# Expert stage of the GAT + MoE kernel: half-layer semaphores, bias add split over two engines, last step one expert later, gate kept in its own tile

A Trainium2 kernel in raw Bass, reviewed for correctness before it was run.

## The reference

~~~python
import numpy as np
import jax
import jax.numpy as jnp
def _softmax(x, axis=-1):
    return jax.nn.softmax(x, axis=axis)
def _gelu(x):
    return jax.nn.gelu(x, approximate=True)
def _silu(x):
    return jax.nn.silu(x)
def _sigmoid(x):
    return jax.nn.sigmoid(x)
def _layernorm(x, axis=-1, eps=1e-05):
    m = jnp.mean(x, axis=axis, keepdims=True)
    v = jnp.var(x, axis=axis, keepdims=True)
    return (x - m) / jnp.sqrt(v + eps)
def _scatter_add(tgt, idx, src, axis=0):
    return tgt.at[idx].add(src)
def _segment_sum(src, seg, n):
    return jax.ops.segment_sum(src, seg, n)
kernel_name = 'mk_adj_ffn_d1_adj_r2_55b7b3'
def setup_inputs(seed: int=0):
    np.random.seed(seed)
    _w = jnp.asarray
    def _rec_inputs():
        import jax
        import jax.numpy as jnp
        _gk = jax.random.key(seed)
        x = 7.22e-05 + 1 * jax.random.normal(jax.random.fold_in(_gk, 1), (1354, 512), jnp.float32)
        _a = jax.random.bernoulli(jax.random.fold_in(_gk, 2), 0.0014771, (1354, 1354))
        _a = jnp.logical_or(_a, jnp.swapaxes(_a, -1, -2))
        _a = jnp.logical_or(_a, jnp.eye(1354, dtype=bool))
        adj = _a.astype(jnp.int32)
        return (x, adj)
    x, adj = _rec_inputs()
    def _L0_gnn_setup():
        import jax, jax.numpy as jnp
        import numpy as np
        N = 4096
        F_IN = 512
        F_OUT = 512
        ALPHA = 0.2
        NEG_INF = -9000000000000000.0
        key = jax.random.key(seed)
        k0, k1, k2, k3, k4 = jax.random.split(key, 5)
        input = jax.random.normal(k0, (N, F_IN), dtype=jnp.float32)
        W = jax.random.normal(k1, (F_IN, F_OUT), dtype=jnp.float32) * np.sqrt(2.0 / (F_IN + F_OUT)).astype(np.float32)
        a1 = jax.random.normal(k2, (F_OUT, 1), dtype=jnp.float32) * 0.05
        a2 = jax.random.normal(k3, (F_OUT, 1), dtype=jnp.float32) * 0.05
        adj = jax.random.randint(k4, (N, N), 0, 2, dtype=jnp.int32)
        return {'input': input, 'adj': adj, 'W': W, 'a1': a1, 'a2': a2}
    _L0_gnn_all = _L0_gnn_setup()
    _L0_gnn_in = {k: v for k, v in _L0_gnn_all.items() if k in ('W', 'a1', 'a2')}
    del _L0_gnn_all
    def _L0_ffn_setup():
        import jax, jax.numpy as jnp
        import numpy as np
        key = jax.random.key(seed)
        ks = jax.random.split(key, 5)
        B, T, D, E = (4, 1024, 512, 8)
        inputs = jax.random.normal(ks[0], (B, T, D), dtype=jnp.float32)
        Wr = jax.random.normal(ks[1], (D, E), dtype=jnp.float32) * 0.02
        br = jnp.zeros((E,), dtype=jnp.float32)
        W1 = jax.random.normal(ks[2], (E, D, D), dtype=jnp.float32) * 0.02
        b1 = jnp.zeros((E, D), dtype=jnp.float32)
        W2 = jax.random.normal(ks[3], (E, D, D), dtype=jnp.float32) * 0.02
        b2 = jnp.zeros((E, D), dtype=jnp.float32)
        return {'inputs': inputs, 'Wr': Wr, 'br': br, 'W1': W1, 'b1': b1, 'W2': W2, 'b2': b2}
    _L0_ffn_all = _L0_ffn_setup()
    _L0_ffn_in = {k: v for k, v in _L0_ffn_all.items() if k in ('Wr', 'br', 'W1', 'b1', 'W2', 'b2')}
    del _L0_ffn_all
    return {'x': x, 'adj': adj, 'L0_gnn_W': _L0_gnn_in['W'], 'L0_gnn_a1': _L0_gnn_in['a1'], 'L0_gnn_a2': _L0_gnn_in['a2'], 'L0_ffn_Wr': _L0_ffn_in['Wr'], 'L0_ffn_br': _L0_ffn_in['br'], 'L0_ffn_W1': _L0_ffn_in['W1'], 'L0_ffn_b1': _L0_ffn_in['b1'], 'L0_ffn_W2': _L0_ffn_in['W2'], 'L0_ffn_b2': _L0_ffn_in['b2']}
def reference(x, adj, L0_gnn_W, L0_gnn_a1, L0_gnn_a2, L0_ffn_Wr, L0_ffn_br, L0_ffn_W1, L0_ffn_b1, L0_ffn_W2, L0_ffn_b2):
    import jax
    import jax.numpy as jnp
    def _L0_gnn_ref(input, adj, W, a1, a2):
        import jax, jax.numpy as jnp
        import numpy as np
        N = 4096
        F_IN = 512
        F_OUT = 512
        ALPHA = 0.2
        NEG_INF = -9000000000000000.0
        h = input @ W
        f1 = h @ a1
        f2 = h @ a2
        e = jax.nn.leaky_relu(f1 + f2.T, negative_slope=ALPHA)
        neg = jnp.asarray(NEG_INF, dtype=e.dtype)
        scores = jnp.where(adj > 0, e, neg)
        attention = jax.nn.softmax(scores, axis=1)
        h_prime = attention @ h
        return jax.nn.relu(h_prime)
    def _L0_ffn_ref(inputs, Wr, br, W1, b1, W2, b2):
        import jax, jax.numpy as jnp
        import numpy as np
        B, T, D = inputs.shape
        E = Wr.shape[1]
        x = inputs.reshape(B * T, D)
        N = x.shape[0]
        C = N // E
        logits = x @ Wr + br
        probs = jax.nn.softmax(logits, axis=-1)
        gate = jnp.max(probs, axis=-1, keepdims=True)
        idx = jnp.argmax(probs, axis=-1)
        mask = jax.nn.one_hot(idx, E, dtype=jnp.float32)
        pos = (jnp.cumsum(mask, axis=0) * mask).astype(jnp.int32)
        mask = mask * (pos < C).astype(jnp.float32)
        mask_flat = jnp.sum(mask, axis=-1, keepdims=True)
        gate = gate * mask_flat
        combine = (gate * mask_flat * jax.nn.one_hot(idx, E, dtype=jnp.float32))[..., None] * jax.nn.one_hot(pos, C, dtype=jnp.float32)
        dispatch = combine
        expert_in = jnp.einsum('nd,nec->ecd', x, dispatch)
        h = jax.nn.relu(jnp.einsum('ecd,edf->ecf', expert_in, W1) + b1[:, None, :])
        eo = jnp.einsum('ecf,efd->ecd', h, W2) + b2[:, None, :]
        out = jnp.einsum('ecd,nec->nd', eo, combine)
        return out.reshape(B, T, D)
    x = x + _L0_gnn_ref(_layernorm(x, axis=-1), adj, L0_gnn_W, L0_gnn_a1, L0_gnn_a2)
    x = x + _L0_ffn_ref(_layernorm(x, axis=-1)[None], L0_ffn_Wr, L0_ffn_br, L0_ffn_W1, L0_ffn_b1, L0_ffn_W2, L0_ffn_b2)[0]
    return x
_drawn_inputs = setup_inputs
def setup_inputs(seed=0):
    import zlib
    import numpy as np
    out = dict(_drawn_inputs(seed))
    spreads = {'L0_ffn_br': (0.0, 0.517), 'L0_ffn_b1': (0.0, 0.8), 'L0_ffn_b2': (0.0, 0.41)}
    factors = {'L0_ffn_Wr': 2.811, 'L0_ffn_W1': 8.0, 'L0_ffn_W2': 5.857}
    for name, (base, spread) in spreads.items():
        noise = np.random.default_rng([zlib.crc32(name.encode()), seed]).standard_normal(out[name].shape)
        drawn = base * np.exp(spread * noise) if base else spread * noise
        out[name] = jnp.asarray(drawn.astype(out[name].dtype))
    for name, factor in factors.items():
        out[name] = (out[name] * factor).astype(out[name].dtype)
    return out
~~~

## The kernel before

This version passed the check below.

Parts that the change does not touch are left out, as marked.

~~~python
from contextlib import ExitStack
import concourse.bass as bass
from concourse import mybir
ALU = mybir.AluOpType
ACT = mybir.ActivationFunctionType
AX = mybir.AxisListType
F32 = mybir.dt.float32
F32R = mybir.dt.float32r
BF16 = mybir.dt.bfloat16
I32 = mybir.dt.int32
U32 = mybir.dt.uint32
P = 128
MASKED = -9e15
SLOPE = 0.2
EPS = 1e-5
LEAST = -3.0e38
def gat_moe(nc, x, adj, W, a1, a2, Wr, br, W1, b1, W2, b2, out):
    N, D = x.shape
    E = Wr.shape[1]
    KC = D // P
    NT = (N + P - 1) // P
    TAIL = N - (NT - 1) * P
    CAP = N // E - 1
    CAP2 = CAP - P
    SLOTS = E * CAP
    ROW = D + 2
    NOWHERE = 5000
    H0 = D // 2
    WC = D + 2
    BANKS3 = (0, 4, 8, NT)
    assert D == 512 and E == 8 and P < CAP <= 2 * P and NT == 11 and TAIL < P
    x1_d = nc.dram_tensor("x1_rows", [N, D], F32).ap()
    disp = nc.dram_tensor("dispatched", [SLOTS + N, ROW], F32).ap()
# ... lines 34 to 37 left out
    with ExitStack() as ctx:
        def sb(name, shape, dt=F32):
            return ctx.enter_context(nc.sbuf_tensor(name, shape, dt))
        def sem(name):
            return ctx.enter_context(nc.semaphore(name))
# ... lines 43 to 80 left out
        rstd2 = sb("rstd2", [P, 1])
        f1 = sb("f1", [P, NT])
        f2_c = sb("f2_c", [P, 1])
        f2 = sb("f2", [P, NT])
# ... lines 85 to 116 left out
        disp_o = score2[:, 0:2 * ROW].rearrange("p (j n) -> p j n", j=2)
        dispatched = (disp_s, disp_o)
        gx_t = [prob[:, i, 0:KC * CAP].rearrange("p (c n) -> p c n", c=KC) for i in range(2)]
        hid = [adj_s[:, i, 0:KC * CAP].bitcast(F32).rearrange("p (c n) -> p c n", c=KC) for i in range(2)]
        eo_t = [adj_s[:, i, KC * CAP:2 * KC * CAP].bitcast(F32).rearrange("p (c n) -> p c n", c=KC)
                for i in range(2)]
        x1_g = w_raw[:, :, :].rearrange("p (i j) n -> p i j n", i=2)
        fin = vecs[:, :, :].rearrange("p (i j) n -> p i j n", i=2)
        emp = sb("emp", [P, 2])
        tokf = sb("tokf", [P, 2])
        dest = sb("dest", [P, 2, 2], U32)
        src = sb("src", [P, 2, 2], U32)
        banks = [ctx.enter_context(nc.psum_tensor(f"bank{i}", [P, 512], F32)) for i in range(8)]
        xt_ps = (banks[0], banks[1])
        h_ps = ((banks[2], banks[3]), (banks[4], banks[5]))
# ... lines 132 to 134 left out
        x2_ps, logit_ps, pos_ps = banks[6], banks[7], banks[0]
        gx_ps, hid_ps, eo_ps, y_ps = ((banks[0], banks[1]), (banks[2], banks[3]),
                                      (banks[4], banks[5]), (banks[6], banks[7]))
        s_x = [sem("s_x_even"), sem("s_x_odd")]
# ... lines 139 to 141 left out
        s_w1 = [sem("s_w1_0"), sem("s_w1_1")]
        s_w2 = [sem("s_w2_0"), sem("s_w2_1")]
        s_const, s_fill, s_held = sem("s_const"), sem("s_fill"), sem("s_held")
        s_stat, s_mv, s_ve, s_rstd, s_xn = (sem(n) for n in ("s_stat", "s_mv", "s_ve", "s_rstd", "s_xn"))
# ... lines 146 to 163 left out
            sem(n) for n in ("s_lg", "s_nmax", "s_pe8", "s_top", "s_idx", "s_idxf", "s_onehot"))
        s_zinv, s_gate, s_gx = sem("s_zinv"), sem("s_gate"), sem("s_gx")
        s_post, s_count, s_pos, s_fits, s_place, s_dist, s_slotf, s_slotg, s_slot = (
            sem(n) for n in ("s_post", "s_count", "s_pos", "s_fits", "s_place", "s_dist", "s_slotf", "s_slotg", "s_slot"))
        s_scat = [sem("s_scat0"), sem("s_scat1")]
        s_in = [sem("s_in0"), sem("s_in1")]
        s_gt, s_gxt, s_hid, s_hidv, s_eo, s_eov, s_y, s_fin = (
            sem(n) for n in ("s_gt", "s_gxt", "s_hid", "s_hidv", "s_eo", "s_eov", "s_y", "s_fin"))
        s_emp, s_tok, s_dest = sem("s_emp"), sem("s_tok"), sem("s_dest")
        s_x1g = [sem("s_x1g0"), sem("s_x1g1")]
        s_end = [sem("s_end0"), sem("s_end1")]
        def landed(t, par, each=16):
            return (t - par) * (each // 2) + each
        def after(eng, sem_, t, lag):
            if not isinstance(t, int) or t >= lag:
                eng.wait_ge(sem_, t - (lag - 1))
        def hold(eng, sem_, value):
            eng.wait_ge(sem_, value)
            eng.sem_inc(s_held, 1)
        def sweep(eng, step, lag, ahead, n, first=2, start=None):
            last = (n - 1 - ahead) // 2 * 2
            for i in range(-ahead if start is None else start, first):
                step(i, i % 2)
            with eng.Fori(first // 2, last // 2) as pair:
                step(pair * 2, 0)
                step(pair * 2 + 1, 1)
            for i in range(last, n + lag):
                step(i, i % 2)
        block = ctx.enter_context(nc.Block())
        @block.sync
        def _(sp):
            def load_x(t, par):
                if not there(t):
                    return
                R = rows(t)
                if not isinstance(t, int) or t >= 2:
                    hold(sp, s_x[par], landed(t, par) - 16)
                if isinstance(t, int):
                    sp.dma_start(x_all[0:R, t, :], x[t * P:t * P + R, :]).then_inc(s_x[par], 16)
                else:
                    sp.dma_start(x_all[:, t, :], x[bass.ds(t * P, P), :]).then_inc(s_x[par], 16)
            sweep(sp, load_x, 0, 0, NT)
            sp.dma_start(wr_s[:, :, :], Wr.rearrange("(c p) e -> p c e", p=P)).then_inc(s_small, 16)
            sp.dma_start(br_b[:, :], br.partition_broadcast(P)).then_inc(s_small, 16)
            def load_adj(t, par):
                if not there(t):
                    return
                R = rows(t)
                after(sp, s_fmax, t, 2)
                if isinstance(t, int):
                    sp.dma_start(adj_s[0:R, par, :], adj[t * P:t * P + R, :]).then_inc(s_adj[par], 16)
                else:
                    sp.dma_start(adj_s[:, par, :], adj[bass.ds(t * P, P), :]).then_inc(s_adj[par], 16)
            def store_x1(t, par):
                if not there(t):
                    return
                R = rows(t)
                hold(sp, s_x1, t + 1)
                if not isinstance(t, int) or t >= 2:
                    hold(sp, s_out[par], landed(t, par, 32) - 32)
                for d in (out, x1_d):
                    sp.dma_start(d[bass.ds(t * P, R), :], x_all[0:R, t, :]).then_inc(s_out[par], 16)
            def load_expert(e, par):
                if isinstance(e, int):
                    v1, v2 = W1[e, :, :], W2[e, :, :]
                else:
                    v1 = W1[bass.ds(e, 1), :, :].rearrange("a k n -> (a k) n")
                    v2 = W2[bass.ds(e, 1), :, :].rearrange("a k n -> (a k) n")
                after(sp, s_hid, e, 2)
                sp.dma_start(w1_s[:, par, :, :], v1.rearrange("(c p) n -> p c n", p=P)).then_inc(s_w1[par], 16)
                after(sp, s_eo, e, 2)
                sp.dma_start(w2_s[:, par, :, :], v2.rearrange("(c p) n -> p c n", p=P)).then_inc(s_w2[par], 16)
            load_adj(0, 0)
            load_adj(1, 1)
            sp.wait_ge(s_fill, 3)
            ZP = SLOTS // 12
            sp.dma_start(disp[0:SLOTS, :].rearrange("(p j) n -> p j n", p=ZP),
                         zeros[0:ZP, :].unsqueeze(1).broadcast_to([ZP, 12, ROW])).then_inc(s_zero, 16)
            def tile(t, par):
                if there(t + 2) and not (isinstance(t, int) and t < 0):
                    load_adj(t + 2, par)
                store_x1(t - 1, 1 - par)
# ... lines 246 to 248 left out
            load_expert(1, 1)
            with sp.Fori(1, 8 // 2) as pair:
                t = pair * 2
                tile(t, 0)
                tile(t + 1, 1)
            for t in range(8, NT + 1):
                tile(t, t % 2)
            def load_rows(e, par):
                after(sp, s_fin, e, 2)
                base = e * CAP
                d = dispatched[par]
                sp.dma_start(d[:, 0, :], disp[bass.ds(base, P), :]).then_inc(s_in[par], 16)
                sp.dma_start(d[0:CAP2, 1, :], disp[bass.ds(base + P, CAP2), :]).then_inc(s_in[par], 16)
            sp.wait_ge(s_scat[0], landed(10, 0))
            sp.wait_ge(s_scat[1], landed(9, 1))
            def expert(e, par):
                if not isinstance(e, int) or e >= 2:
                    load_expert(e, par)
                load_rows(e, par)
            sweep(sp, expert, 0, 0, E)
            sp.wait_ge(s_end[0], 32 * (E // 2))
            sp.wait_ge(s_end[1], 32 * (E // 2))
        @block.gpsimd
        def _(pool):
            pool.memset(ident[:, :], 0.0).then_inc(s_fill, 1)
            pool.memset(upto[:, :], 1.0).then_inc(s_fill, 1)
            pool.memset(zeros[:, :], 0.0).then_inc(s_fill, 1)
            pool.memset(half[:, :], -0.5).then_inc(s_const, 1)
            pool.wait_ge(s_fill, 2)
            pool.affine_select(out=ident[:, :], in_=ident[:, :], compare_op=ALU.not_equal, fill=1.0,
                               base=0, pattern=[[-1, P]], channel_multiplier=1).then_inc(s_const, 1)
            pool.affine_select(out=upto[:, :], in_=upto[:, :], compare_op=ALU.is_ge, fill=0.0,
# ... lines 281 to 292 left out
            def power(t, par):
                if not there(t):
                    return
                R = rows(t)
                pool.wait_ge(s_ve, t + 1)
                after(pool, s_xn, t, 2)
                pool.tensor_tensor(rstd[0:R, par, :], ve[0:R, par, :], half[0:R, :], ALU.pow).then_inc(s_rstd, 1)
            sweep(pool, power, 0, 0, NT)
            def residual(t, par):
                R = rows(t)
                pool.wait_ge(s_relu, t + 1)
                pool.tensor_tensor(x_all[0:R, t, :], x_all[0:R, t, :], relu_s[0:R, :], ALU.add).then_inc(s_x1, 1)
            def power2(t, par):
                R = rows(t)
                pool.wait_ge(s_ve2, t + 1)
                pool.tensor_tensor(rstd2[0:R, :], ve2[0:R, :], half[0:R, :], ALU.pow).then_inc(s_rstd2, 1)
            def place_rows(t, par):
                R = rows(t)
                hold(pool, s_pos, t + 1)
                pool.tensor_scalar(fits[0:R, :], pos[0:R, par, :], float(CAP), None, ALU.is_le).then_inc(s_fits, 1)
                pool.tensor_scalar(place[0:R, :], idxf[0:R, par, :], float(CAP), pos[0:R, par, :], ALU.mult,
                                   ALU.add).then_inc(s_place, 1)
                dump = dump1[0:R, bass.ds(t, 1)]
                hold(pool, s_place, t + 1)
                pool.tensor_tensor(place_d[0:R, :], place[0:R, :], dump, ALU.subtract).then_inc(s_dist, 1)
                hold(pool, s_dist, t + 1)
                pool.tensor_tensor(slot_f[0:R, :], place_d[0:R, :], fits[0:R, :], ALU.mult).then_inc(s_slotf, 1)
                hold(pool, s_slotf, t + 1)
                pool.tensor_tensor(slot_g[0:R, :], slot_f[0:R, :], dump, ALU.add).then_inc(s_slotg, 1)
                hold(pool, s_slotg, t + 1)
                if not isinstance(t, int) or t >= 2:
                    hold(pool, s_scat[par], landed(t, par) - 16)
                pool.tensor_scalar(slot[0:R, par, :], slot_g[0:R, :], -1.0, None, ALU.add).then_inc(s_slot, 1)
            def scatter(t, par):
                R = rows(t)
                pool.wait_ge(s_gx, t + 1)
                hold(pool, s_slot, t + 1)
                pool.indirect_dma_start(disp, bass.IndirectOffsetOnAxis(ap=slot[0:R, par, :], axis=0),
                                        row_s[0:R, par, :], None).then_inc(s_scat[par], 16)
            def tile(t, par):
# ... lines 333 to 339 left out
            pool.wait_ge(s_const, 10)
            sweep(pool, tile, 3, 2, NT, first=4, start=1)
            def gather_x1(e, par):
                hold(pool, s_dest, e + 1)
                for j, R in ((0, P), (1, CAP2)):
                    pool.indirect_dma_start(x1_g[0:R, par, j, :], None, x1_d,
                                            bass.IndirectOffsetOnAxis(ap=src[0:R, par, j:j + 1], axis=0)
                                            ).then_inc(s_x1g[par], 16)
            def scatter_out(e, par):
                hold(pool, s_fin, e + 1)
                for j, R in ((0, P), (1, CAP2)):
                    pool.indirect_dma_start(out, bass.IndirectOffsetOnAxis(ap=dest[0:R, par, j:j + 1], axis=0),
                                            fin[0:R, par, j, :], None, bounds_check=N - 1, oob_is_err=False
                                            ).then_inc(s_end[par], 16)
            pool.wait_ge(s_out[0], landed(10, 0, 32))
            pool.wait_ge(s_out[1], landed(9, 1, 32))
            def expert(e, par):
                if there(e, E):
                    scatter_out(e, par)
                if there(e + 1, E):
                    gather_x1(e + 1, 1 - par)
            sweep(pool, expert, 0, 1, E)
        @block.scalar
        def _(act):
            act.dma_start(w_raw[:, :, :], W.rearrange("(c p) n -> p c n", p=P)).then_inc(s_w, 16)
            act.dma_start(a1_b[:, :], a1.rearrange("n o -> (n o)").partition_broadcast(P)).then_inc(s_a, 16)
            act.dma_start(a2_b[:, :], a2.rearrange("n o -> (n o)").partition_broadcast(P)).then_inc(s_a, 16)
            act.wait_ge(s_w, 16)
            act.activation(w_hi[:, :, 0:H0], w_raw[:, :, 0:H0], ACT.Copy).then_inc(s_whi, 1)
            act.activation(w_hi[:, :, H0 + 2:WC], w_raw[:, :, H0:D], ACT.Copy).then_inc(s_whi, 1)
            def x_high(t, par):
                R = rows(t)
# ... lines 372 to 375 left out
            def h_high(t, par):
                R = rows(t)
# ... lines 378 to 381 left out
            def tile1(t, par):
                if there(t + 1):
                    x_high(t + 1, 1 - par)
                if there(t):
                    h_high(t, par)
                if isinstance(t, int) and t == -1:
                    act.wait_ge(s_wa2t, 1)
                    act.activation(wa2_b[:, :], row_ps[0][:, :], ACT.Copy).then_inc(s_wa2b, 1)
            sweep(act, tile1, 0, 1, NT)
            act.wait_ge(s_wlo, 3)
            act.dma_start(b_rows[:, 0, :], b1.rearrange("e (c p) -> (e c) p", p=P)).then_inc(s_bias, 16)
# ... lines 393 to 397 left out
            act.wait_ge(s_bt, 1)
            act.activation(b_cols[:, :, :], row_ps[2][:, 0:2 * E * KC].rearrange("p (j n) -> p j n", j=2),
                           ACT.Copy).then_inc(s_bc, 1)
            def relu_out(t, par):
                R = rows(t)
# ... lines 403 to 407 left out
            def p_high(t, par, b):
                R = rows(t)
# ... lines 410 to 419 left out
            def low_slope(t, par):
                R = rows(t)
                act.wait_ge(s_off, 2 * (t + 1))
                act.activation(score2[0:R, :], score[0:R, :], ACT.Identity, scale=SLOPE, bias=off_b[0:R, :]
                               ).then_inc(s_low, 1)
            def exps(t, par):
                R = rows(t)
# ... lines 427 to 431 left out
            def x2_copy(t, par):
                R = rows(t)
# ... lines 434 to 436 left out
            def exp8(t, par):
                R = rows(t)
                act.wait_ge(s_nmax, t + 1)
                act.activation(pe8[0:R, :], logit[0:R, :], ACT.Exp, bias=nmax[0:R, :],
                               accum_out=zsum[0:R, :]).then_inc(s_pe8, 1)
            def gated(t, par):
                R = rows(t)
# ... lines 444 to 462 left out
                if there(t + 1):
                    p_high(t + 1, 1 - par, 2)
            act.wait_ge(s_zero, 16)
            sweep(act, tile2, 2, 2, NT, first=4)
            def gx_copy(e, par):
                act.wait_ge(s_gt, e + 1)
                after(act, s_hid, e, 2)
                for j in range(2):
                    ins = act.activation(gx_t[par][:, 2 * j:2 * j + 2, :],
                                         gx_ps[j][:, 0:2 * CAP].rearrange("p (c n) -> p c n", c=2), ACT.Copy)
                ins.then_inc(s_gxt, 1)
            def hid_relu(e, par):
                after(act, s_eo, e, 2)
                act.wait_ge(s_hid, e + 1)
                for c in range(KC):
                    ins = act.activation(hid[par][:, c, :], hid_ps[c // 2][:, (c % 2) * CAP:(c % 2 + 1) * CAP],
                                         ACT.Relu, bias=b_cols[:, 0, bass.ds(e * KC + c, 1)])
                ins.then_inc(s_hidv, 1)
            act.wait_ge(s_bc, 1)
            def expert(e, par):
                if there(e, E):
                    hid_relu(e, par)
                if there(e + 1, E):
                    gx_copy(e + 1, 1 - par)
            sweep(act, expert, 0, 1, E)
        @block.vector
        def _(dve):
            def stats(t, par):
                R = rows(t)
                dve.wait_ge(s_x[par], landed(t, par))
                dve.bn_stats(stat[0:R, :], x_all[0:R, t, :]).then_inc(s_stat, 1)
                hold(dve, s_stat, t + 1)
                dve.bn_aggr(mv[0:R, par, :], stat[0:R, :]).then_inc(s_mv, 1)
                dve.wait_ge(s_mv, t + 1)
                after(dve, s_rstd, t, 2)
                dve.tensor_scalar(ve[0:R, par, :], mv[0:R, par, 1:2], EPS, None, ALU.add).then_inc(s_ve, 1)
            def normal(t, par):
                R = rows(t)
# ... lines 501 to 503 left out
                dve.tensor_scalar(xn[0:R, par, :], x_all[0:R, t, :], mv[0:R, par, 0:1], rstd[0:R, par, :],
                                  ALU.subtract, ALU.mult).then_inc(s_xn, 1)
            def x_low(t, par):
                R = rows(t)
# ... lines 508 to 511 left out
            def dot_f2(t, par):
                R = rows(t)
                dve.wait_ge(s_xn, t + 1)
                if isinstance(t, int) and t == 0:
                    dve.wait_ge(s_wa2b, 1)
                after(dve, s_f2c, t, 1)
                dve.tensor_tensor_reduce(junk[0:R, :], xn[0:R, par, :], wa2_b[0:R, :], 1.0, 0.0, ALU.mult,
                                         ALU.add, f2_c[0:R, :]).then_inc(s_f2, 1)
                dve.wait_ge(s_f2, t + 1)
                dve.tensor_copy(f2[0:R, bass.ds(t, 1)], f2_c[0:R, :]).then_inc(s_f2c, 1)
            def h_low(t, par):
                R = rows(t)
                dve.wait_ge(s_hhi, t + 1)
                for j in range(2):
                    dve.tensor_tensor(h_lo[0:R, t, j * H0:(j + 1) * H0], h_ps[par][j][0:R, 0:H0],
                                      h_hi[0:R, t, j * H0:(j + 1) * H0].bitcast(F32), ALU.subtract)
                dve.tensor_copy(f1[0:R, bass.ds(t, 1)], h_ps[par][0][0:R, H0:H0 + 1]).then_inc(s_hlo, 1)
            def weights1():
                dve.wait_ge(s_w, 16)
                dve.wait_ge(s_a, 32)
                for n, (j, c) in enumerate([(1, c) for c in range(KC)] + [(0, c) for c in range(KC)]):
                    if n:
                        dve.wait_ge(s_wa, n)
                    ab = (a1_b, a2_b)[j]
                    dve.tensor_tensor_reduce(junk[:, :], w_raw[:, c, :], ab[:, :], 1.0, 0.0, ALU.mult,
                                             ALU.add, wa[:, j, c:c + 1]).then_inc(s_wa, 1)
                dve.wait_ge(s_whi, 2)
                dve.tensor_tensor(w_lo[:, :, 0:H0], w_raw[:, :, 0:H0], w_hi[:, :, 0:H0].bitcast(F32),
# ... lines 540 to 561 left out
            def penalty(t, par):
                R = rows(t)
                dve.wait_ge(s_adj[par], landed(t, par))
                dve.tensor_scalar(adj_s[0:R, par, :].bitcast(F32), adj_s[0:R, par, :], 0.0, MASKED,
                                  ALU.is_le, ALU.mult).then_inc(s_pen, 1)
            def scores(t, par):
                R = rows(t)
# ... lines 569 to 573 left out
            def offsets(t, par):
                R = rows(t)
                f1t = f1[0:R, bass.ds(t, 1)]
                dve.wait_ge(s_fmax, t + 1)
                dve.tensor_tensor(zmax[0:R, :], fmax[0:R, :], f1t, ALU.add).then_inc(s_zmax, 1)
                dve.wait_ge(s_zmax, t + 1)
                dve.scalar_tensor_tensor(rmax[0:R, :], zmax[0:R, :], SLOPE, zmax[0:R, :], ALU.mult,
# ... lines 581 to 585 left out
            def argument(t, par):
                R = rows(t)
# ... lines 588 to 590 left out
            def sum_inverse(t, par):
                R = rows(t)
# ... lines 593 to 595 left out
            def p_low(t, par, b):
                R = rows(t)
# ... lines 598 to 609 left out
            def stats2(t, par):
                R = rows(t)
                dve.wait_ge(s_x1, t + 1)
                dve.bn_stats(stat2[0:R, :], x_all[0:R, t, :]).then_inc(s_stat2, 1)
            def variance2(t, par):
                R = rows(t)
                hold(dve, s_stat2, t + 1)
                dve.bn_aggr(mv2[0:R, :], stat2[0:R, :]).then_inc(s_mv2, 1)
                dve.wait_ge(s_mv2, t + 1)
                dve.tensor_scalar(ve2[0:R, :], mv2[0:R, 1:2], EPS, None, ALU.add).then_inc(s_ve2, 1)
            def normal2(t, par):
                R = rows(t)
                dve.wait_ge(s_rstd2, t + 1)
                after(dve, s_gx, t, 2)
                dve.tensor_scalar(xn2[0:R, par, :], x_all[0:R, t, :], mv2[0:R, 0:1], rstd2[0:R, :],
                                  ALU.subtract, ALU.mult).then_inc(s_xn2, 1)
            def route(t, par):
                R = rows(t)
                dve.wait_ge(s_logit, t + 1)
                dve.tensor_tensor(logit[0:R, :], logit_ps[0:R, 0:E], br_b[0:R, :], ALU.add).then_inc(s_lg, 1)
                dve.wait_ge(s_lg, t + 1)
                dve.tensor_reduce(nmax[0:R, :], logit[0:R, :], AX.X, ALU.max, negate=True).then_inc(s_nmax, 1)
            def choose(t, par):
                R = rows(t)
                after(dve, s_place, t, 2)
                if not isinstance(t, int) or t >= 2:
                    hold(dve, s_scat[par], landed(t, par) - 16)
                hold(dve, s_pe8, t + 1)
                dve.max(top8[0:R, :], pe8[0:R, :]).then_inc(s_top, 1)
                dve.reciprocal(zinv[0:R, :], zsum[0:R, :]).then_inc(s_zinv, 1)
                hold(dve, s_top, t + 1)
                dve.max_index(idx8[0:R, :], top8[0:R, :], pe8[0:R, :]).then_inc(s_idx, 1)
                dve.wait_ge(s_zinv, t + 1)
                dve.tensor_tensor(row_s[0:R, par, D:D + 1], top8[0:R, 0:1], zinv[0:R, :], ALU.mult)
                dve.tensor_copy(row_s[0:R, par, D + 1:D + 2], token1[0:R, bass.ds(t, 1)]).then_inc(s_gate, 1)
                dve.wait_ge(s_idx, t + 1)
                dve.tensor_copy(idxf[0:R, par, :], idx8[0:R, 0:1]).then_inc(s_idxf, 1)
# ... lines 647 to 649 left out
            def positions(t, par):
                R = rows(t)
# ... lines 652 to 654 left out
                dve.tensor_tensor_reduce(junk8[0:R, :], pos_ps[0:R, 0:E], onehot[0:R, par, :], 1.0, 0.0,
                                         ALU.mult, ALU.add, pos[0:R, par, :]).then_inc(s_pos, 1)
                dve.tensor_tensor(counts[0:R, :], counts[0:R, :], onehot[0:R, par, :], ALU.add).then_inc(s_count, 1)
            def tile2(t, par):
                if there(t):
# ... lines 660 to 672 left out
                if there(t + 2):
                    offsets(t + 2, par)
                if there(t + 1):
                    p_low(t + 1, 1 - par, 1)
                if there(t - 1):
                    normal2(t - 1, 1 - par)
                if there(t - 3):
                    positions(t - 3, 1 - par)
                if there(t - 2):
                    route(t - 2, par)
                if there(t + 2):
                    argument(t + 2, par)
                if there(t - 2):
                    choose(t - 2, par)
            dve.wait_ge(s_f2b, 3)
            dve.wait_ge(s_const, 10)
            dve.wait_ge(s_small, 32)
            sweep(dve, tile2, 3, 2, NT, first=4)
            def tokens(e, par):
                dve.wait_ge(s_in[par], landed(e, par, 32))
                d = dispatched[par]
                if not isinstance(e, int) or e >= 2:
                    dve.wait_ge(s_end[par], landed(e, par, 32) - 32)
                for j, R in ((0, P), (1, CAP2)):
                    ins = dve.tensor_scalar(emp[0:R, j:j + 1], d[0:R, j, D + 1:D + 2], 1.0, float(NOWHERE),
                                            ALU.is_lt, ALU.mult)
                    dve.tensor_scalar(tokf[0:R, j:j + 1], d[0:R, j, D + 1:D + 2], 1.0, -1.0,
                                      ALU.max, ALU.add)
                    ins = dve.tensor_scalar(src[0:R, par, j:j + 1], d[0:R, j, D + 1:D + 2], 1.0, -1.0,
                                            ALU.max, ALU.add)
                ins.then_inc(s_tok, 1)
                dve.wait_ge(s_tok, e + 1)
                for j, R in ((0, P), (1, CAP2)):
                    ins = dve.tensor_tensor(dest[0:R, par, j:j + 1], emp[0:R, j:j + 1], tokf[0:R, j:j + 1], ALU.add)
                ins.then_inc(s_dest, 1)
            def eo_bias(e, par):
                dve.wait_ge(s_eo, e + 1)
                after(dve, s_y, e, 2)
                for c in range(KC):
                    ins = dve.tensor_scalar(eo_t[par][:, c, :], eo_ps[c // 2][:, (c % 2) * CAP:(c % 2 + 1) * CAP],
                                            b_cols[:, 1, bass.ds(e * KC + c, 1)], None, ALU.add)
                ins.then_inc(s_eov, 1)
            def final(e, par):
                dve.wait_ge(s_y, e + 1)
                dve.wait_ge(s_x1g[par], landed(e, par, 32))
                for j, R in ((0, P), (1, CAP2)):
                    ins = dve.scalar_tensor_tensor(fin[0:R, par, j, :], y_ps[j][0:R, :],
                                                   dispatched[par][0:R, j, D:D + 1], x1_g[0:R, par, j, :],
                                                   ALU.mult, ALU.add)
                ins.then_inc(s_fin, 1)
            def expert(e, par):
                if there(e, E):
                    eo_bias(e, par)
                    final(e, par)
                if there(e + 1, E):
                    tokens(e + 1, 1 - par)
            dve.wait_ge(s_bc, 1)
            sweep(dve, expert, 0, 1, E)
        @block.tensor
        def _(pe):
            pe.wait_ge(s_const, 2)
            def x_turn(t, par):
                R = rows(t)
                pe.wait_ge(s_xn, t + 1)
                after(pe, s_xlo, t, 2)
                for c in range(KC):
                    ins = pe.transpose(xt_ps[par][:, c * P:c * P + R], xn[0:R, par, c * P:(c + 1) * P],
                                       ident[0:R, 0:R])
                ins.then_inc(s_xt, 1)
            def h_product(t, par):
                R = rows(t)
# ... lines 744 to 752 left out
            def tile1(t, par):
                if there(t + 1):
                    x_turn(t + 1, 1 - par)
                if isinstance(t, int) and t == -1:
                    pe.wait_ge(s_wa, KC)
                    for c in range(KC):
                        ins = pe.matmul(row_ps[0][:, c * P:(c + 1) * P], wa[:, 1, c:c + 1].broadcast_to([P, P]),
                                        ident[:, :], start=True, stop=True)
                    ins.then_inc(s_wa2t, 1)
                    pe.wait_ge(s_wlo, 3)
                    pe.wait_ge(s_const, 5)
                if there(t):
                    h_product(t, par)
            sweep(pe, tile1, 0, 1, NT)
            pe.wait_ge(s_f2c, NT)
            pe.wait_ge(s_wa2b, 1)
            for b in range(3):
                for t in range(BANKS3[b], BANKS3[b + 1]):
                    R = rows(t)
                    o = (t - BANKS3[b]) * P
                    ins = pe.matmul(row_ps[b][:, o:o + R], f2[0:R, t:t + 1].broadcast_to([R, P]), ident[0:R, 0:R],
                                    start=True, stop=True)
                ins.then_inc(s_row, 1)
            pe.wait_ge(s_bias, 32)
            pe.wait_ge(s_f2b, 3)
            for j in range(2):
                ins = pe.transpose(row_ps[2][:, j * E * KC:(j + 1) * E * KC], b_rows[:, j, :],
                                   ident[0:E * KC, 0:E * KC])
            ins.then_inc(s_bt, 1)
            def p_turn(t, par, b):
                R = rows(t)
                pe.wait_ge(s_prob, t + 1)
                after(pe, s_plo[b], t, 1)
                for k in range(BANKS3[b], BANKS3[b + 1]):
                    K = rows(k)
# ... lines 788 to 790 left out
            def attend(t, par, b):
                R = rows(t)
# ... lines 793 to 795 left out
                for k in range(BANKS3[b], BANKS3[b + 1]):
                    K = rows(k)
# ... lines 798 to 802 left out
            def x2_turn(t, par):
                R = rows(t)
                pe.wait_ge(s_xn2, t + 1)
                after(pe, s_x2, t, 1)
                for c in range(KC):
                    ins = pe.transpose(x2_ps[:, c * P:c * P + R], xn2[0:R, par, c * P:(c + 1) * P],
                                       ident[0:R, 0:R])
                ins.then_inc(s_x2t, 1)
            def logits(t, par):
                R = rows(t)
# ... lines 813 to 818 left out
            def positions(t, par):
                R = rows(t)
# ... lines 821 to 824 left out
            def tile2(t, par):
# ... lines 826 to 835 left out
                if there(t - 3):
                    positions(t - 3, 1 - par)
                if there(t + 1):
                    p_turn(t + 1, 1 - par, 2)
# ... lines 840 to 846 left out
            pe.wait_ge(s_small, 32)
            sweep(pe, tile2, 3, 2, NT, first=4)
            def in_turn(e, par):
                pe.wait_ge(s_in[par], landed(e, par, 32))
                after(pe, s_gxt, e, 1)
                for c in range(KC):
                    o = (c % 2) * CAP
                    for j, R in ((0, P), (1, CAP2)):
                        ins = pe.transpose(gx_ps[c // 2][:, o + j * P:o + j * P + R],
                                           dispatched[par][0:R, j, c * P:(c + 1) * P], ident[0:R, 0:R])
                ins.then_inc(s_gt, 1)
            def layer(ps, w, v, f0=0, f1=KC):
                for f in range(f0, f1):
                    for c in range(KC):
                        ins = pe.matmul(ps[f // 2][:, (f % 2) * CAP:(f % 2 + 1) * CAP],
                                        w[:, c, f * P:(f + 1) * P], v[:, c, :], start=(c == 0), stop=(c == KC - 1))
                return ins
            def first_layer(e, par):
                pe.wait_ge(s_w1[par], landed(e, par))
                pe.wait_ge(s_gxt, e + 1)
                after(pe, s_hidv, e, 1)
                layer(hid_ps, w1_s[:, par, :, :], gx_t[par]).then_inc(s_hid, 1)
            def second_layer(e, par, half):
                if half == 0:
                    pe.wait_ge(s_w2[par], landed(e, par))
                    pe.wait_ge(s_hidv, e + 1)
                    after(pe, s_eov, e, 1)
                ins = layer(eo_ps, w2_s[:, par, :, :], hid[par], half * KC // 2, (half + 1) * KC // 2)
                if half == 1:
                    ins.then_inc(s_eo, 1)
            def out_turn(e, par):
                pe.wait_ge(s_eov, e + 1)
                after(pe, s_fin, e, 1)
                for j, R in ((0, P), (1, CAP2)):
                    for c in range(KC):
                        ins = pe.transpose(y_ps[j][0:R, c * P:(c + 1) * P], eo_t[par][:, c, j * P:j * P + R],
                                           ident[:, :])
                ins.then_inc(s_y, 1)
            def expert(e, par):
                if there(e, E):
                    first_layer(e, par)
                if there(e - 1, E):
                    out_turn(e - 1, 1 - par)
                if there(e, E):
                    second_layer(e, par, 0)
                if there(e + 1, E):
                    in_turn(e + 1, 1 - par)
                if there(e, E):
                    second_layer(e, par, 1)
            sweep(pe, expert, 1, 1, E)
_INS = ["x", "adj", "L0_gnn_W", "L0_gnn_a1", "L0_gnn_a2", "L0_ffn_Wr", "L0_ffn_br", "L0_ffn_W1",
        "L0_ffn_b1", "L0_ffn_W2", "L0_ffn_b2"]
def kernel(**inputs):
    import numpy as _np
    import concourse.bacc as _bacc
# ... lines 902 to 905 left out
    for name in _INS:
        a = _np.ascontiguousarray(inputs[name])
        arrays[f"in_{name}_dram"] = a
        args.append(nc.dram_tensor(f"in_{name}_dram", a.shape, _mybir.dt.from_np(a.dtype), kind="ExternalInput").ap())
    shape = inputs["x"].shape
    args.append(nc.dram_tensor("out_0_dram", shape, _mybir.dt.float32, kind="ExternalOutput").ap())
    gat_moe(nc, *args)
    r = _run(nc, [arrays], core_ids=[0])
    return r.results[0]["out_0_dram"]
~~~

## The change

The change overlaps more work in the loop over the eight experts. Each expert layer signals after every PSUM bank (two increments per expert on `s_hid`, `s_eo`, `s_y` and `s_fin`), so consumers can start on the first half. The second bias add is split between ScalarE (`eo_bias_low`) and VectorE (`eo_bias_high`), and `final` and `scatter_out` run one step later. The gate is copied into `gate_s`, so the dispatched rows can be reloaded once `in_turn` and `tokens` have read them. In the attention loop, VectorE's `positions` moves behind `route` and `argument`.

~~~diff
--- before.py
+++ after.py
@@ -121,8 +121,9 @@
         eo_t = [adj_s[:, i, KC * CAP:2 * KC * CAP].bitcast(F32).rearrange("p (c n) -> p c n", c=KC)
                 for i in range(2)]
         x1_g = w_raw[:, :, :].rearrange("p (i j) n -> p i j n", i=2)
         fin = vecs[:, :, :].rearrange("p (i j) n -> p i j n", i=2)
+        gate_s = sb("gate_s", [P, 2, 2])
         emp = sb("emp", [P, 2])
         tokf = sb("tokf", [P, 2])
         dest = sb("dest", [P, 2, 2], U32)
         src = sb("src", [P, 2, 2], U32)
@@ -166,18 +167,21 @@
         s_post, s_count, s_pos, s_fits, s_place, s_dist, s_slotf, s_slotg, s_slot = (
             sem(n) for n in ("s_post", "s_count", "s_pos", "s_fits", "s_place", "s_dist", "s_slotf", "s_slotg", "s_slot"))
         s_scat = [sem("s_scat0"), sem("s_scat1")]
         s_in = [sem("s_in0"), sem("s_in1")]
-        s_gt, s_gxt, s_hid, s_hidv, s_eo, s_eov, s_y, s_fin = (
-            sem(n) for n in ("s_gt", "s_gxt", "s_hid", "s_hidv", "s_eo", "s_eov", "s_y", "s_fin"))
+        s_gt, s_gxt, s_hidv, s_eol, s_eov = (sem(n) for n in ("s_gt", "s_gxt", "s_hidv", "s_eol", "s_eov"))
+        s_hid, s_eo, s_y, s_fin = (sem(n) for n in ("s_hid", "s_eo", "s_y", "s_fin"))
         s_emp, s_tok, s_dest = sem("s_emp"), sem("s_tok"), sem("s_dest")
         s_x1g = [sem("s_x1g0"), sem("s_x1g1")]
         s_end = [sem("s_end0"), sem("s_end1")]
         def landed(t, par, each=16):
             return (t - par) * (each // 2) + each
         def after(eng, sem_, t, lag):
             if not isinstance(t, int) or t >= lag:
                 eng.wait_ge(sem_, t - (lag - 1))
+        def after_halves(eng, sem_, e, lag):
+            if not isinstance(e, int) or e >= lag:
+                eng.wait_ge(sem_, e * 2 - 2 * (lag - 1))
         def hold(eng, sem_, value):
             eng.wait_ge(sem_, value)
             eng.sem_inc(s_held, 1)
         def sweep(eng, step, lag, ahead, n, first=2, start=None):
@@ -228,11 +232,11 @@
                     v1, v2 = W1[e, :, :], W2[e, :, :]
                 else:
                     v1 = W1[bass.ds(e, 1), :, :].rearrange("a k n -> (a k) n")
                     v2 = W2[bass.ds(e, 1), :, :].rearrange("a k n -> (a k) n")
-                after(sp, s_hid, e, 2)
+                after_halves(sp, s_hid, e, 2)
                 sp.dma_start(w1_s[:, par, :, :], v1.rearrange("(c p) n -> p c n", p=P)).then_inc(s_w1[par], 16)
-                after(sp, s_eo, e, 2)
+                after_halves(sp, s_eo, e, 2)
                 sp.dma_start(w2_s[:, par, :, :], v2.rearrange("(c p) n -> p c n", p=P)).then_inc(s_w2[par], 16)
             load_adj(0, 0)
             load_adj(1, 1)
             sp.wait_ge(s_fill, 3)
@@ -253,9 +257,10 @@
                 tile(t + 1, 1)
             for t in range(8, NT + 1):
                 tile(t, t % 2)
             def load_rows(e, par):
-                after(sp, s_fin, e, 2)
+                after(sp, s_gt, e, 2)
+                after(sp, s_tok, e, 2)
                 base = e * CAP
                 d = dispatched[par]
                 sp.dma_start(d[:, 0, :], disp[bass.ds(base, P), :]).then_inc(s_in[par], 16)
                 sp.dma_start(d[0:CAP2, 1, :], disp[bass.ds(base + P, CAP2), :]).then_inc(s_in[par], 16)
@@ -345,21 +350,21 @@
                     pool.indirect_dma_start(x1_g[0:R, par, j, :], None, x1_d,
                                             bass.IndirectOffsetOnAxis(ap=src[0:R, par, j:j + 1], axis=0)
                                             ).then_inc(s_x1g[par], 16)
             def scatter_out(e, par):
-                hold(pool, s_fin, e + 1)
                 for j, R in ((0, P), (1, CAP2)):
+                    hold(pool, s_fin, e * 2 + j + 1)
                     pool.indirect_dma_start(out, bass.IndirectOffsetOnAxis(ap=dest[0:R, par, j:j + 1], axis=0),
                                             fin[0:R, par, j, :], None, bounds_check=N - 1, oob_is_err=False
                                             ).then_inc(s_end[par], 16)
             pool.wait_ge(s_out[0], landed(10, 0, 32))
             pool.wait_ge(s_out[1], landed(9, 1, 32))
             def expert(e, par):
-                if there(e, E):
-                    scatter_out(e, par)
+                if there(e - 1, E):
+                    scatter_out(e - 1, 1 - par)
                 if there(e + 1, E):
                     gather_x1(e + 1, 1 - par)
-            sweep(pool, expert, 0, 1, E)
+            sweep(pool, expert, 1, 1, E)
         @block.scalar
         def _(act):
             act.dma_start(w_raw[:, :, :], W.rearrange("(c p) n -> p c n", p=P)).then_inc(s_w, 16)
             act.dma_start(a1_b[:, :], a1.rearrange("n o -> (n o)").partition_broadcast(P)).then_inc(s_a, 16)
@@ -465,26 +470,36 @@
             act.wait_ge(s_zero, 16)
             sweep(act, tile2, 2, 2, NT, first=4)
             def gx_copy(e, par):
                 act.wait_ge(s_gt, e + 1)
-                after(act, s_hid, e, 2)
+                after_halves(act, s_hid, e, 2)
                 for j in range(2):
                     ins = act.activation(gx_t[par][:, 2 * j:2 * j + 2, :],
                                          gx_ps[j][:, 0:2 * CAP].rearrange("p (c n) -> p c n", c=2), ACT.Copy)
                 ins.then_inc(s_gxt, 1)
             def hid_relu(e, par):
-                after(act, s_eo, e, 2)
-                act.wait_ge(s_hid, e + 1)
+                after_halves(act, s_eo, e, 2)
                 for c in range(KC):
+                    if c % 2 == 0:
+                        act.wait_ge(s_hid, e * 2 + c // 2 + 1)
                     ins = act.activation(hid[par][:, c, :], hid_ps[c // 2][:, (c % 2) * CAP:(c % 2 + 1) * CAP],
                                          ACT.Relu, bias=b_cols[:, 0, bass.ds(e * KC + c, 1)])
                 ins.then_inc(s_hidv, 1)
+            def eo_bias_low(e, par):
+                act.wait_ge(s_eo, e * 2 + 1)
+                after_halves(act, s_y, e, 2)
+                for c in range(KC // 2):
+                    ins = act.activation(eo_t[par][:, c, :], eo_ps[0][:, c * CAP:(c + 1) * CAP],
+                                         ACT.Identity, bias=b_cols[:, 1, bass.ds(e * KC + c, 1)])
+                ins.then_inc(s_eol, 1)
             act.wait_ge(s_bc, 1)
             def expert(e, par):
                 if there(e, E):
                     hid_relu(e, par)
                 if there(e + 1, E):
                     gx_copy(e + 1, 1 - par)
+                if there(e, E):
+                    eo_bias_low(e, par)
             sweep(act, expert, 0, 1, E)
         @block.vector
         def _(dve):
             def stats(t, par):
@@ -675,14 +690,14 @@
                 if there(t + 1):
                     p_low(t + 1, 1 - par, 1)
                 if there(t - 1):
                     normal2(t - 1, 1 - par)
-                if there(t - 3):
-                    positions(t - 3, 1 - par)
                 if there(t - 2):
                     route(t - 2, par)
                 if there(t + 2):
                     argument(t + 2, par)
+                if there(t - 3):
+                    positions(t - 3, 1 - par)
                 if there(t - 2):
                     choose(t - 2, par)
             dve.wait_ge(s_f2b, 3)
             dve.wait_ge(s_const, 10)
@@ -693,8 +708,9 @@
                 d = dispatched[par]
                 if not isinstance(e, int) or e >= 2:
                     dve.wait_ge(s_end[par], landed(e, par, 32) - 32)
                 for j, R in ((0, P), (1, CAP2)):
+                    dve.tensor_copy(gate_s[0:R, par, j:j + 1], d[0:R, j, D:D + 1])
                     ins = dve.tensor_scalar(emp[0:R, j:j + 1], d[0:R, j, D + 1:D + 2], 1.0, float(NOWHERE),
                                             ALU.is_lt, ALU.mult)
                     dve.tensor_scalar(tokf[0:R, j:j + 1], d[0:R, j, D + 1:D + 2], 1.0, -1.0,
                                       ALU.max, ALU.add)
@@ -704,31 +720,30 @@
                 dve.wait_ge(s_tok, e + 1)
                 for j, R in ((0, P), (1, CAP2)):
                     ins = dve.tensor_tensor(dest[0:R, par, j:j + 1], emp[0:R, j:j + 1], tokf[0:R, j:j + 1], ALU.add)
                 ins.then_inc(s_dest, 1)
-            def eo_bias(e, par):
-                dve.wait_ge(s_eo, e + 1)
-                after(dve, s_y, e, 2)
-                for c in range(KC):
-                    ins = dve.tensor_scalar(eo_t[par][:, c, :], eo_ps[c // 2][:, (c % 2) * CAP:(c % 2 + 1) * CAP],
+            def eo_bias_high(e, par):
+                dve.wait_ge(s_eo, e * 2 + 2)
+                after_halves(dve, s_y, e, 2)
+                for c in range(KC // 2, KC):
+                    ins = dve.tensor_scalar(eo_t[par][:, c, :], eo_ps[1][:, (c % 2) * CAP:(c % 2 + 1) * CAP],
                                             b_cols[:, 1, bass.ds(e * KC + c, 1)], None, ALU.add)
                 ins.then_inc(s_eov, 1)
             def final(e, par):
-                dve.wait_ge(s_y, e + 1)
                 dve.wait_ge(s_x1g[par], landed(e, par, 32))
                 for j, R in ((0, P), (1, CAP2)):
-                    ins = dve.scalar_tensor_tensor(fin[0:R, par, j, :], y_ps[j][0:R, :],
-                                                   dispatched[par][0:R, j, D:D + 1], x1_g[0:R, par, j, :],
-                                                   ALU.mult, ALU.add)
-                ins.then_inc(s_fin, 1)
+                    dve.wait_ge(s_y, e * 2 + j + 1)
+                    dve.scalar_tensor_tensor(fin[0:R, par, j, :], y_ps[j][0:R, :], gate_s[0:R, par, j:j + 1],
+                                             x1_g[0:R, par, j, :], ALU.mult, ALU.add).then_inc(s_fin, 1)
             def expert(e, par):
+                if there(e - 1, E):
+                    final(e - 1, 1 - par)
                 if there(e, E):
-                    eo_bias(e, par)
-                    final(e, par)
+                    eo_bias_high(e, par)
                 if there(e + 1, E):
                     tokens(e + 1, 1 - par)
             dve.wait_ge(s_bc, 1)
-            sweep(dve, expert, 0, 1, E)
+            sweep(dve, expert, 1, 1, E)
         @block.tensor
         def _(pe):
             pe.wait_ge(s_const, 2)
             def x_turn(t, par):
@@ -854,46 +869,45 @@
                     for j, R in ((0, P), (1, CAP2)):
                         ins = pe.transpose(gx_ps[c // 2][:, o + j * P:o + j * P + R],
                                            dispatched[par][0:R, j, c * P:(c + 1) * P], ident[0:R, 0:R])
                 ins.then_inc(s_gt, 1)
-            def layer(ps, w, v, f0=0, f1=KC):
-                for f in range(f0, f1):
+            def layer(ps, w, v, done):
+                for f in range(KC):
                     for c in range(KC):
                         ins = pe.matmul(ps[f // 2][:, (f % 2) * CAP:(f % 2 + 1) * CAP],
                                         w[:, c, f * P:(f + 1) * P], v[:, c, :], start=(c == 0), stop=(c == KC - 1))
-                return ins
+                    if f % 2 == 1:
+                        ins.then_inc(done, 1)
             def first_layer(e, par):
                 pe.wait_ge(s_w1[par], landed(e, par))
                 pe.wait_ge(s_gxt, e + 1)
                 after(pe, s_hidv, e, 1)
-                layer(hid_ps, w1_s[:, par, :, :], gx_t[par]).then_inc(s_hid, 1)
-            def second_layer(e, par, half):
-                if half == 0:
-                    pe.wait_ge(s_w2[par], landed(e, par))
-                    pe.wait_ge(s_hidv, e + 1)
-                    after(pe, s_eov, e, 1)
-                ins = layer(eo_ps, w2_s[:, par, :, :], hid[par], half * KC // 2, (half + 1) * KC // 2)
-                if half == 1:
-                    ins.then_inc(s_eo, 1)
+                layer(hid_ps, w1_s[:, par, :, :], gx_t[par], s_hid)
+            def second_layer(e, par):
+                pe.wait_ge(s_w2[par], landed(e, par))
+                pe.wait_ge(s_hidv, e + 1)
+                after(pe, s_eol, e, 1)
+                after(pe, s_eov, e, 1)
+                layer(eo_ps, w2_s[:, par, :, :], hid[par], s_eo)
             def out_turn(e, par):
-                pe.wait_ge(s_eov, e + 1)
-                after(pe, s_fin, e, 1)
-                for j, R in ((0, P), (1, CAP2)):
-                    for c in range(KC):
-                        ins = pe.transpose(y_ps[j][0:R, c * P:(c + 1) * P], eo_t[par][:, c, j * P:j * P + R],
-                                           ident[:, :])
-                ins.then_inc(s_y, 1)
+                after_halves(pe, s_fin, e, 1)
+                for half_, done in ((0, s_eol), (1, s_eov)):
+                    pe.wait_ge(done, e + 1)
+                    for j, R in ((0, P), (1, CAP2)):
+                        for c in range(half_ * KC // 2, (half_ + 1) * KC // 2):
+                            ins = pe.transpose(y_ps[j][0:R, c * P:(c + 1) * P], eo_t[par][:, c, j * P:j * P + R],
+                                               ident[:, :])
+                        if half_:
+                            ins.then_inc(s_y, 1)
             def expert(e, par):
                 if there(e, E):
                     first_layer(e, par)
+                if there(e + 1, E):
+                    in_turn(e + 1, 1 - par)
                 if there(e - 1, E):
                     out_turn(e - 1, 1 - par)
                 if there(e, E):
-                    second_layer(e, par, 0)
-                if there(e + 1, E):
-                    in_turn(e + 1, 1 - par)
-                if there(e, E):
-                    second_layer(e, par, 1)
+                    second_layer(e, par)
             sweep(pe, expert, 1, 1, E)
 _INS = ["x", "adj", "L0_gnn_W", "L0_gnn_a1", "L0_gnn_a2", "L0_ffn_Wr", "L0_ffn_br", "L0_ffn_W1",
         "L0_ffn_b1", "L0_ffn_W2", "L0_ffn_b2"]
 def kernel(**inputs):
~~~

## The check

The check is the build for the chip, then a run in the instruction-level simulator with its race detector on. The run must end, and the outputs must be finite and agree with the reference within bounds. The ways it can end:

A. it passes
B. a data race: two accesses to the same memory (SBUF, PSUM or DRAM) that nothing orders, a PSUM bank conflict among them
C. a semaphore race: a wait that different increments can meet, or an increment or clear that is not ordered with a wait and can change what the wait sees
D. deadlock or hang: instructions wait on each other for ever, whether the build finds the cycle, the simulator stops, or the run times out
E. NaN or inf turns up in an output or on the way
F. wrong values: finite, but they differ from the reference by more than the check allows
G. a read of memory that was never written or still holds another tile's data, or an access out of bounds
H. the build refuses the kernel: no space, an operand or instruction that the hardware rules do not allow, or a check of the builder such as low-precision accumulation
I. the chip stops the program with an error

## The review, before the run

The sizes are CAP = 168, CAP2 = 40, KC = 4 and E = 8. `sweep(.., 1, 1, E)` gives steps -1..1, a loop over 2..5, then 6..8. Step 8 runs `out_turn(7)`, `final(7)` and `scatter_out(7)`, so no expert is lost.

**Counts.**
- `layer` increments at f = 1 and f = 3, so expert e ends at 2e+2.
- `after_halves(.., e, 2)` waits for 2e-2, which is both halves of e-2. This is right for w1, w2, `gx_t`, `hid` and `eo_t`.
- `after_halves(pe, s_fin, e, 1)` waits for 2e, which is both `final` ops of e-1. `s_y` rises twice per expert, only under `if half_:`.
- Each of these semaphores has one producing engine. `s_in`, `s_x1g`, `s_w1` and `s_w2` get their next increments only after the earlier waits have passed.

**PSUM.**
- hid (banks 2 and 3): ScalarE reads bank 2 after 2e+1 while PE fills bank 3.
- eo (4 and 5): ScalarE reads only bank 4, VectorE only bank 5. `second_layer` waits for both `s_eol` and `s_eov`.
- y (6 and 7): `final` j=0 reads bank 6 while PE writes bank 7.
- First use of 6 and 7: `out_turn(0)` now writes both after `s_eol` alone. ScalarE had already run `x2_copy(10)` and `exp8(10)`. The latter waited for `s_nmax`, which follows VectorE's read of `logit_ps`, so both banks are free.

**Dispatched rows.** `load_rows(e)` waits for `s_gt` and `s_tok` >= e-1. The only readers left are `in_turn(e-2)` and `tokens(e-2)`, so this suffices.

**gate_s.** Both copies precede the `src` op that carries `s_tok`, and VectorE waits for `s_tok`, so `final` reads a finished value. It is rewritten two experts later, behind the `s_end` wait.

**x1_g, fin, dest, src.**
- `gather_x1(e)` follows `scatter_out(e-2)`, which held for both `s_fin` increments of e-2.
- `tokens(e)` waits for the `s_end` of e-2 before `dest`, `src` and later `fin` are rewritten.

**eo_t in adj_s.** ScalarE now writes columns 672..1007. Its earlier `low_slope(10)` waited for `s_off`, which follows VectorE's last read of that tile.

**Deadlock.**
- In step e, PE runs `first_layer(e)`, `in_turn(e+1)`, `out_turn(e-1)`, `second_layer(e)`.
- `out_turn(e-1)` needs `final(e-2)`, `eo_bias_low(e-1)` and `eo_bias_high(e-1)`, all from step e-1 of their engines.
- `tokens(e+1)` needs `scatter_out(e-1)`, which follows `final(e-1)` in the same VectorE step, and a gather whose `s_dest` came one step earlier.
- SP's wait for `s_eo` >= 2e-2 is met at PE step e-2. No cycle.

**positions.** It still precedes `choose`, which writes the other parity of `onehot`. By the visible code, `route` and `argument` need nothing that this step's `positions` produces. Some PE, ScalarE and Pool bodies are not shown, which leaves a small risk.

**Least trusted: `emp` and `tokf`.**
- Both have one buffer. The `dest` ops of `tokens(e)` read them and `tokens(e+1)` writes them, all on VectorE.
- Before, `final(e)` stood between; its `s_x1g` wait implied `s_dest`.
- From `tokens(2)` on, order still follows: the awaited `scatter_out(e-1)` is issued after `gather_x1(e)` held for `s_dest` >= e+1.
- `tokens(1)` has no `s_end` wait. Between it and `tokens(0)` stands only `eo_bias_high(0)`, whose `s_eo` does not depend on `s_dest`.
- What remains is a write after a read in one in-order queue, with two other ops between. The Trainium skill's VectorE page says the next op does not start until the pipe has emptied, though a next op that is not held starts earlier, and measures only read-after-write as unsafe. The writes themselves are ordered by `s_tok`.
- `after(dve, s_f2c, t, 1)` in `dot_f2` guards just such a pair. A detector that counts only semaphores would report this one.

**Rest.** `Identity` with a `b_cols` bias matches forms already used. `gate_s` adds 16 bytes per partition. The arithmetic is unchanged.

Chances: A 63, B 24, C 3, D 4, E 1, F 2, G 1, H 2, I 0.

Forecast: A.

## The result

The version failed with a data race.

~~~text
RaceCondition: Single-core race (core 0)
WRITE(emp) without proper synchronization with prior op READ(emp) which is DVE instruction #469, but this WRITE is only synchronized with DVE instructions through #468.
Prior Instruction I-2197 : DVE TensorTensor wait:S[s_tok]>=1 out=[dt.uint32@dest_set:[[4, 128], [1, 1]]] in=[dt.float32@emp_set:[[2, 128], [1, 1]], dt.float32@tokf_set:[[2, 128], [1, 1]]] op=AluOpType.add 
Current Instruction I-2204 : DVE TensorScalarPtr out=[dt.float32@emp_set:[[2, 128], [1, 1]]] in=[dt.float32@score2_set+513:[[1354, 128], [1, 1]], 1, 5000] op0=AluOpType.is_lt reverse0=False op1=AluOpType.mult reverse1=False apply_transpose=False is_tensor_scalar_addr=False is_scalar_tensor_tensor=False is_tensor_tensor_scan=False negate_second_output=False 
~~~

## The repair

A later version passed the same check. Against the failing version:

~~~diff
--- before.py
+++ after.py
@@ -702,18 +702,19 @@
             dve.wait_ge(s_f2b, 3)
             dve.wait_ge(s_const, 10)
             dve.wait_ge(s_small, 32)
             sweep(dve, tile2, 3, 2, NT, first=4)
             def tokens(e, par):
                 dve.wait_ge(s_in[par], landed(e, par, 32))
                 d = dispatched[par]
                 if not isinstance(e, int) or e >= 2:
                     dve.wait_ge(s_end[par], landed(e, par, 32) - 32)
+                after(dve, s_dest, e, 1)
                 for j, R in ((0, P), (1, CAP2)):
                     dve.tensor_copy(gate_s[0:R, par, j:j + 1], d[0:R, j, D:D + 1])
                     ins = dve.tensor_scalar(emp[0:R, j:j + 1], d[0:R, j, D + 1:D + 2], 1.0, float(NOWHERE),
                                             ALU.is_lt, ALU.mult)
                     dve.tensor_scalar(tokf[0:R, j:j + 1], d[0:R, j, D + 1:D + 2], 1.0, -1.0,
                                       ALU.max, ALU.add)
                     ins = dve.tensor_scalar(src[0:R, par, j:j + 1], d[0:R, j, D + 1:D + 2], 1.0, -1.0,
                                             ALU.max, ALU.add)
                 ins.then_inc(s_tok, 1)
~~~

## Why

**The fault.** `emp` is a single `[P, 2]` buffer. `tokens(e)` writes it and then reads it in the `dest` ops; `tokens(e+1)` writes it again. After the change, no semaphore puts the `dest` reads of `tokens(0)` before the `emp` write of `tokens(1)`.

**Placing the message.** The prior instruction waits on `S[s_tok]>=1`, so it belongs to `tokens(0)`. It covers 128 partitions, which makes it the j=0 `dest` op:

`ins = dve.tensor_tensor(dest[0:R, par, j:j + 1], emp[0:R, j:j + 1], tokf[0:R, j:j + 1], ALU.add)`

The current instruction reads `score2_set+513`. `disp_o` is a view of `score2`, serves the odd experts, and D+1 = 513 is the token column of j=0. With step -1 running `tokens(0)` and step 0 running `tokens(1)`, this is the j=0 `emp` write of `tokens(1)`.

The message says the write is ordered only through #468, while the read is #469. In code order the op just before the j=0 `dest` op is the j=1 `src` op, which carries `s_tok`. VectorE itself waited for that, and the count agrees. No wait that VectorE makes between the two ops covers #469.

**How the order was lost.** Before the change, VectorE's step 0 ran `eo_bias(0)`, `final(0)`, `tokens(1)`.
- `final(0)` waited for `s_x1g[0]` >= 32.
- Those 32 come from the two DMAs of `gather_x1(0)`, issued after `hold(pool, s_dest, e + 1)`.
- The wait therefore implied `s_dest` >= 1, and so the end of the `dest` ops.

The change runs `final(e - 1, 1 - par)` one step later. Step 0 is now only `eo_bias_high(0)` and `tokens(1)`. Their waits ahead of the `emp` write are `s_eo` >= 2 and `s_in[1]` >= 32. Neither chain passes through `s_dest`: PE's layers and SP's `load_rows(1)` do not wait for it. The `s_end` wait in `tokens` applies only from e = 2.

From `tokens(2)` on, an order can be traced. It waits for `s_end[0]` >= 32, which comes from `scatter_out(0)`. Pool issues that after `gather_x1(1)` has held for `s_dest` >= 2. By this tracing only `tokens(1)` is exposed. `tokf` has the same pair; the tool stopped at `emp` and does not report on it.

**The repair.** The one changed line is

`after(dve, s_dest, e, 1)`

For e = 0 it emits nothing. For e >= 1 it waits for `s_dest` >= e. `s_dest` rises once per expert, on the j=1 `dest` op, the last of the pair on the same queue. The wait therefore places both `dest` ops of expert e-1 before any write of `tokens(e)`, for `emp` and `tokf` alike. It cannot block for ever, since VectorE issued the awaited increment itself one step earlier.

This is a real ordering by completion, so it cures the missing order and does not merely hide it. For e >= 2 it repeats an order the `s_end` chain already gave.

All other parts of the change stand untouched in the version that passed: the half-layer counts, the split bias add, `gate_s`, the new `load_rows` waits and the moved `positions`. None of them alone is the fault. The later `final` matters only because its wait had carried the order.

Doubling `emp` and `tokf` by parity should also remove the pair (not run). Whether the detector would have reported any further pair had it gone on past `emp` without the repair is not shown.

## On a chip

Harm looks unlikely but was not run on a chip: the pair is a write after a read in VectorE's one queue, with the j=1 `dest` op, two `eo_bias_high` ops and a `tensor_copy` between. The Trainium skill's VectorE page has an op's last input consumed before the drain that precedes the next op, and the stale cases it measures are reads after writes, not this direction; it also says that a next op that is not held starts earlier, and it gives no promise for this case.

## The review in hindsight

The review named the cause and chose another letter. It found the exact pair and the exact trip ("`tokens(1)` has no `s_end` wait"), and it saw that the moved `final` had carried the order through `s_x1g`.

The step that went wrong is resting the forecast on "What remains is a write after a read in one in-order queue, with two other ops between." That settles the risk by how the engine runs, while the check is a race detector. The review raised the doubt whether queue order counts as synchronization for the detector, but its forecast leaned on it counting.

The code argued against this. In `dot_f2`, `after(dve, s_f2c, t, 1)` makes VectorE wait for its own copy out of `f2_c` before it overwrites `f2_c`: the same write after a read on the same queue. In `stats`, the wait on `s_mv` likewise stands between one trip's read of `stat` and the next trip's write. The review quoted the first guard and wrote that a detector counting only semaphores "would report this one", yet gave B only 24.

The rest of the review holds: the doubled counts, the banks, `gate_s`, the step order and the absence of a deadlock all survive unchanged in the version that passed.

## What to carry to other kernels

When a step is moved to a later trip, list every order its waits gave to neighbouring code, not only the data it consumes itself. A single-buffered scratch tile may have been protected only by such a wait. Check the first trips separately, because guards of the form `e >= 2` leave trip 1 bare. In this run the race detector did not accept VectorE's program order as synchronization for a write after a read, so look in each such pair for a semaphore wait, direct or through a chain, that covers the read.
